# A change to a kernel

A Trainium2 kernel in raw Bass for eight cores. Each change is traced through the code before it is run; then its result is given, and at the end why.

## The inputs

From the reference program:

~~~python
kernel_name = 'mk_seq_preln_d1_jaxref_1024_1d2050'
def setup_inputs(seed: int = 0):
    np.random.seed(seed)
    _w = jnp.asarray
    def _L0_attn_setup():
        import jax, jax.numpy as jnp
        import numpy as np
        import math
        from functools import partial
        N_HEAD = 16
        CHUNK = 64
        key = jax.random.key(seed)
        ks = jax.random.split(key, 5)
        B, T, D = (4, 4096, 1024)
        s = 0.02
        return {'x': jax.random.normal(ks[0], (B, T, D), jnp.float32), 'Wq': jax.random.normal(ks[1], (D, D), jnp.float32) * s, 'Wk': jax.random.normal(ks[2], (D, D), jnp.float32) * s, 'Wv': jax.random.normal(ks[3], (D, D), jnp.float32) * s, 'Wo': jax.random.normal(ks[4], (D, D), jnp.float32) * s, 'alpha_raw': jnp.zeros((1, N_HEAD, 1, 1), jnp.float32), 'beta_raw': jnp.zeros((1, N_HEAD, 1, 1), jnp.float32)}
    _L0_attn_in = _L0_attn_setup()
    def _L0_ffn_setup():
        import jax, jax.numpy as jnp
        import numpy as np
        DM, NE, ES, ESZ = (1024, 16, 4, 64)
        BATCH, SEQ = (8, 2048)
        key = jax.random.key(seed)
        k = jax.random.split(key, 5)
        scale = 0.02
        return {'x': jax.random.normal(k[0], (BATCH, SEQ, DM), dtype=jnp.float32), 'controller': jax.random.normal(k[1], (DM, NE, ES), dtype=jnp.float32) * scale, 'f1': jax.random.normal(k[2], (DM, NE, ES, ESZ), dtype=jnp.float32) * scale, 'f2': jax.random.normal(k[3], (NE, ES, ESZ, DM), dtype=jnp.float32) * scale, 'bias': jax.random.normal(k[4], (NE, ES, ESZ), dtype=jnp.float32) * scale}
    _L0_ffn_in = _L0_ffn_setup()
    _d = {
        "L0_attn_x": _L0_attn_in["x"],
        "L0_attn_Wq": _L0_attn_in["Wq"],
        "L0_attn_Wk": _L0_attn_in["Wk"],
        "L0_attn_Wv": _L0_attn_in["Wv"],
        "L0_attn_Wo": _L0_attn_in["Wo"],
        "L0_attn_alpha_raw": _L0_attn_in["alpha_raw"],
        "L0_attn_beta_raw": _L0_attn_in["beta_raw"],
        "L0_ffn_controller": _L0_ffn_in["controller"],
        "L0_ffn_f1": _L0_ffn_in["f1"],
        "L0_ffn_f2": _L0_ffn_in["f2"],
        "L0_ffn_bias": _L0_ffn_in["bias"],
    }
    _x0 = _d["L0_attn_x"]
    _d["L0_attn_x"] = jax.random.normal(jax.random.fold_in(jax.random.key(seed), 1), (16, 2048, 1024), dtype=_x0.dtype)
    del _x0
    return _d
~~~

## The kernel

This version passes the check below. Parts that the changes do not touch are left out, as marked.

~~~python
import numpy as np
from contextlib import ExitStack
import concourse.bass as bass
import concourse.mybir as mybir
from concourse.bass_utils import run_bass_kernel_spmd
F32 = mybir.dt.float32
BF16 = mybir.dt.bfloat16
AF = mybir.ActivationFunctionType
ALU = mybir.AluOpType
AX = mybir.AxisListType.X
NCORE = 8
TC = 4096
D = 1024
NH = 16
NT = 32
NCONST = 16 * 15
PREP = 13
NY = 6
NR = 9
class Signal:
    def __init__(self, sem):
        self.sem = sem
        self.n = 0
    def on(self, ins, by=1):
        ins.then_inc(self.sem, by)
        self.n += by
        return self.n
def hrow(h):
    return (h % 2) * 8 + h // 2
def build_nc():
    nc = bass.Bass("TRN2", target_bir_lowering=False)
    ap = {}
    def din(name, shape):
        ap[name] = nc.dram_tensor(name, shape, F32, kind="ExternalInput").ap()
        return ap[name]
# ... lines 36 to 40 left out
    ctrl_h = din("ctrl", [D, 64])
    f1_h = din("f1w", [4096, D])
    f2_h = din("f2w", [4096, D])
    bias_h = din("bias", [128, 32])
    araw_h = din("araw", [128, 8])
    braw_h = din("braw", [128, 8])
    ident_h = din("ident", [128, 128])
    maskj_h = din("maskj", [64, 64])
    masklo_h = din("masklo", [64, 64])
# ... lines 50 to 52 left out
    out_h = nc.dram_tensor("out", [TC, D], F32, kind="ExternalOutput").ap()
    x1_d = nc.dram_tensor("x1d", [TC, D], BF16, kind="Internal").ap()
    f1_d = nc.dram_tensor("f1d", [4096, D], BF16, kind="Internal").ap()
    f2_d = nc.dram_tensor("f2d", [4096, D], BF16, kind="Internal").ap()
    with ExitStack() as ctx:
        def sb(stack, name, shape, dt=BF16):
            return stack.enter_context(nc.sbuf_tensor(name, shape, dt))
        def ps(stack, name, shape, dt=F32):
            return stack.enter_context(nc.psum_tensor(name, shape, dt))
        def sem(name):
            return ctx.enter_context(nc.semaphore(name))
        ident_bf = sb(ctx, "ident_bf", [128, 128])
        ones1 = sb(ctx, "ones1", [1, 128], F32)
        cst = sb(ctx, "cst", [128, 4], F32)
        tie_sb = sb(ctx, "tie_sb", [1, 128], F32)
        ctrl_sb = sb(ctx, "ctrl_sb", [128, 512])
        bias_sb = sb(ctx, "bias_sb", [128, 32], F32)
        gmask_sb = sb(ctx, "gmask_sb", [128, 8])
        phase_a(nc, ctx, sb, ps, sem, locals())
        phase_b(nc, ctx, sb, ps, sem, locals())
    return nc
def phase_a(nc, ctx, sb, ps, sem, env):
    x_h, x1_d = env["x_h"], env["x1_d"]
    wq_h, wk_h, wv_h, wo_h = env["wq_h"], env["wk_h"], env["wv_h"], env["wo_h"]
    ident_bf, cst, ones1 = env["ident_bf"], env["cst"], env["ones1"]
    tie_sb, ctrl_sb, bias_sb, gmask_sb = env["tie_sb"], env["ctrl_sb"], env["bias_sb"], env["gmask_sb"]
    f1_d, f2_d, f1_h, f2_h = env["f1_d"], env["f2_d"], env["f1_h"], env["f2_h"]
    s_const = sem("s_const")
    s_wk = sem("s_wk")
    s_wv = sem("s_wv")
    s_wq = sem("s_wq")
    s_wo = sem("s_wo")
    s_x = [sem(f"s_xin{b}") for b in range(3)]
    s_xr = [sem(f"s_xres{b}") for b in range(2)]
    s_x1st = [sem(f"s_x1st{b}") for b in range(2)]
    s_cast = sem("s_cast")
    s_prep = sem("s_prep")
    s_esig = sem("s_esig")
    s_stat = sem("s_stat")
    s_ln = sem("s_ln")
# ... lines 93 to 112 left out
    s_pa = sem("s_pa")
    s_a = sem("s_a")
    s_ai = sem("s_ai")
    s_pb = sem("s_pb")
# ... lines 117 to 128 left out
    s_ptm = sem("s_ptm")
    s_pden = sem("s_pden")
    s_lden = sem("s_lden")
    s_rec = sem("s_rec")
    s_pn = sem("s_pn")
# ... lines 134 to 138 left out
    with ExitStack() as pa:
# ... lines 140 to 145 left out
        mj = sb(pa, "mj", [128, 64])
        eye2 = sb(pa, "eye2", [128, 64])
        onesblk = sb(pa, "onesblk", [128, 128])
        ab_sb = sb(pa, "ab_sb", [128, 16], F32)
        nega = sb(pa, "nega", [128, 8], F32)
        b01 = sb(pa, "b01", [128, 8], F32)
        x_sb = [sb(pa, f"x{b}", [128, 1024], F32) for b in range(3)]
        xr_sb = [sb(pa, f"xr{b}", [128, 1024], F32) for b in range(2)]
# ... lines 154 to 168 left out
        A = [sb(pa, f"A{k}", [128, 1024]) for k in range(5)]
        AI = [sb(pa, f"AI{k}", [128, 1024]) for k in range(6)]
        B = [sb(pa, f"B{k}", [128, 1024]) for k in range(5)]
        W = [sb(pa, f"W{k}", [128, 1024]) for k in range(2)]
        Wf = sb(pa, "Wf", [128, 1024])
        RHS = sb(pa, "RHS", [128, 1024])
# ... lines 175 to 177 left out
        PT = sb(pa, "PT", [128, 1024])
        rden = sb(pa, "rden", [128, 1024], F32)
        Pn = sb(pa, "Pn", [128, 1024])
        o_fm = sb(pa, "o_fm", [128, 1024])
# ... lines 182 to 185 left out
        psW = ps(pa, "psW", [128, 1024])
        psY = ps(pa, "psY", [128, 1024])
        psT = psD0[:, :].bitcast(BF16)
        def heads(ap):
            return ap.rearrange("p (h c) -> p h c", c=64)
        def by_mask(m):
            return m[:, :].unsqueeze(1).broadcast_to([128, 16, 64])
        def home(h, s, k):
            return s if h % 2 == 0 or k % 2 == 0 else 1 - s
        def sync(y):
            def load_x(t):
                y.dma_start(out=x_sb[t % 3][0:64, :], in_=x_h[t * 64:t * 64 + 64, :]).then_inc(s_x[t % 3], 16)
                y.dma_start(out=x_sb[t % 3][64:128, :],
                            in_=x_h[2048 + t * 64:2048 + t * 64 + 64, :]).then_inc(s_x[t % 3], 16)
            def load_xr(t):
                y.dma_start(out=xr_sb[t % 2][0:64, :], in_=x_h[t * 64:t * 64 + 64, :]).then_inc(s_xr[t % 2], 16)
                y.dma_start(out=xr_sb[t % 2][64:128, :],
                            in_=x_h[2048 + t * 64:2048 + t * 64 + 64, :]).then_inc(s_xr[t % 2], 16)
            def store_x1(t):
                y.wait_ge(s_x1, 2 * t + 2)
                y.dma_start(out=x1_d[t * 128:t * 128 + 128, :], in_=x1_sb[t % 2][:]).then_inc(s_x1st[t % 2], 16)
            load_x(0)
            load_x(1)
            load_x(2)
            load_xr(0)
            load_xr(1)
            for i in range(-2, NT + 3):
                if i + 5 < NT:
                    y.wait_ge(s_xn, i + 3)
                    load_x(i + 5)
                if 0 <= i - 3 < NT:
                    store_x1(i - 3)
                    if i - 1 < NT:
                        load_xr(i - 1)
            y.wait_ge(s_x1st[0], 16 * (NT // 2))
            y.wait_ge(s_x1st[1], 16 * (NT // 2))
        def pool(g):
            g.dma_start(out=ident_bf[:], in_=env["ident_h"]).then_inc(s_const, 16)
            for w_sb, w_h, s_land in ((wk_sb, wk_h, s_wk),):
                g.dma_start(out=w_sb[:, :].rearrange("p (c n) -> p c n", c=8),
                            in_=w_h.rearrange("(c p) n -> p c n", p=128)).then_inc(s_land, 16)
            g.dma_start(out=ab_sb[:, 0:8], in_=env["araw_h"]).then_inc(s_const, 16)
            g.dma_start(out=ab_sb[:, 8:16], in_=env["braw_h"]).then_inc(s_const, 16)
            for m_sb, m_h in ((mj, env["maskj_h"]), (mlo, env["masklo_h"]), (mup, env["maskup_h"]),
                              (eye2, env["ident_h"][0:64, 0:64])):
                g.dma_start(out=m_sb[0:64, :], in_=m_h).then_inc(s_const, 16)
                g.dma_start(out=m_sb[64:128, :], in_=m_h).then_inc(s_const, 16)
            g.dma_start(out=tie_sb[:], in_=env["tie_h"]).then_inc(s_const, 16)
            g.dma_start(out=ctrl_sb[:, :].rearrange("p (c n) -> p c n", c=8),
                        in_=env["ctrl_h"].rearrange("(c p) n -> p c n", p=128)).then_inc(s_const, 16)
            g.dma_start(out=bias_sb[:], in_=env["bias_h"]).then_inc(s_const, 16)
            g.dma_start(out=gmask_sb[:], in_=env["gmask_h"]).then_inc(s_const, 16)
            for w_sb, w_h, s_land in ((wv_sb, wv_h, s_wv), (wq_sb, wq_h, s_wq), (wo_sb, wo_h, s_wo)):
                g.dma_start(out=w_sb[:, :].rearrange("p (c n) -> p c n", c=8),
                            in_=w_h.rearrange("(c p) n -> p c n", p=128)).then_inc(s_land, 16)
            g.wait_ge(s_const, NCONST)
            g.wait_ge(s_prep, PREP)
            for i in range(0, NT + 3):
                u, e = i - 2, i - 3
                if i < 32:
                    c_h, c_d, r = (f1_h, f1_d, i // 2 * 256) if i % 2 == 0 else (f2_h, f2_d, i // 2 * 256)
                    g.dma_start(out=c_d[r:r + 256, :], in_=c_h[r:r + 256, :]).then_inc(s_cast, 16)
                if i < NT:
                    g.wait_ge(s_kraw, 2 * i + 2)
                    g.tensor_tensor(sq_sb[:], kraw[:], kraw[:], ALU.mult).then_inc(s_sq, 1)
                if 0 <= e < NT - 1:
                    g.wait_ge(s_m, e + 1)
                    g.tensor_tensor(Ms_sb[:, :].rearrange("p (s a c) -> p s a c", s=2, a=8),
                                    M_sb[:, :].rearrange("p (s a c) -> p s a c", s=2, a=8),
                                    b01[:, :].unsqueeze(1).unsqueeze(3).broadcast_to([128, 2, 8, 64]),
                                    ALU.mult).then_inc(s_ms, 1)
                if 0 <= u < NT:
                    g.wait_ge(s_exp, u + 1)
                    g.tensor_tensor(heads(PT[:, :]), heads(PT[:, :]), by_mask(mj), ALU.mult).then_inc(s_ptm, 1)
                if i < NT:
                    g.wait_ge(s_kss, i + 1)
                    g.tensor_scalar_max(kss[:], kss[:], 1e-24).then_inc(s_kmax, 1)
                    g.wait_ge(s_rk, 2 * i + 2)
                    g.tensor_tensor(heads(k_tm[i % 3][:, :]), heads(kraw[:, :]),
                                    rk[:, :].unsqueeze(2).broadcast_to([128, 16, 64]), ALU.mult).then_inc(s_ktm, 1)
                if 0 <= i - 1 < NT:
                    g.wait_ge(s_g, i)
                    g.tensor_tensor(heads(A[0][:, :]), heads(g_sb[:, :]), by_mask(mlo), ALU.mult).then_inc(s_mask, 1)
                if 0 <= u < NT:
                    g.wait_ge(s_rec, u + 1)
                    g.tensor_tensor(Pn[:], PT[:], rden[:], ALU.mult).then_inc(s_pn, 1)
                if 0 <= i - 1 < NT:
                    g.tensor_tensor(heads(B[0][:, :]), heads(g_sb[:, :]), by_mask(mup), ALU.mult).then_inc(s_mask, 1)
                if i < NT:
                    g.wait_ge(s_kfm, i + 1)
                    g.tensor_tensor(ka_fm[i % 3][:, :].rearrange("p (a t) -> p a t", a=8),
                                    k_fm[i % 3][:, :].rearrange("p (a t) -> p a t", a=8),
                                    nega[:, :].unsqueeze(2).broadcast_to([128, 8, 128]), ALU.mult).then_inc(s_ka, 1)
            g.wait_ge(s_cast, 16 * 32)
        def act(s):
            def ln_steps(t):
                s.wait_ge(s_stat, 3 * t + 3)
                s.activation(rstd[:, 0:1], mv[:, 1:2], AF.Ln, bias=cst[:, 0:1]).then_inc(s_ln, 1)
                s.wait_ge(s_ln, 2 * t + 1)
                s.activation(rstd[:, 1:2], rstd[:, 0:1], AF.Exp, scale=-0.5).then_inc(s_ln, 1)
            def power_a(u, k):
                s.wait_ge(s_pa, 5 * u + k)
                s.copy(A[k][:], psX[:, 0:1024]).then_inc(s_a, 1)
            def power_b(u, k):
                s.wait_ge(s_pb, 4 * u + k)
                s.copy(B[k][:], psX[:, 0:1024]).then_inc(s_b, 1)
            def k_half(i, hf):
                s.wait_ge(s_pk, 2 * i + hf + 1)
                s.copy(kraw[:, hf * 512:hf * 512 + 512], (psD0, psD1)[hf][:, :]).then_inc(s_kraw, 1)
            def v_half(i, hf):
                s.wait_ge(s_pv, 2 * i + hf + 1)
                s.copy(v_tm[i % 3][:, hf * 512:hf * 512 + 512], (psD0, psD1)[hf][:, :]).then_inc(s_v, 1)
            def q_half(i, hf):
                s.wait_ge(s_pq, 2 * i + hf + 1)
                s.copy(q_fm[i % 3][:, hf * 512:hf * 512 + 512], (psD0, psD1)[hf][:, :]).then_inc(s_q, 1)
            s.wait_ge(s_const, NCONST)
            s.activation(ab_sb[:, :], ab_sb[:, :], AF.Exp, scale=-1.0).then_inc(s_esig, 1)
            s.wait_ge(s_prep, PREP)
            ln_steps(0)
            for i in range(-1, NT + 3):
                u = i - 2
                proj = 0 <= i < NT
                solve = 0 <= u < NT
                if proj:
                    k_half(i, 0)
                if solve:
                    power_a(u, 1)
                if proj:
                    k_half(i, 1)
                if solve:
                    power_b(u, 1)
                if proj:
                    v_half(i, 0)
                if solve:
                    power_a(u, 2)
                    power_b(u, 2)
                if proj:
                    v_half(i, 1)
                if solve:
                    power_a(u, 3)
                    s.wait_ge(s_psc, u + 1)
                    s.activation(PT[:], psY[:, 0:1024], AF.Exp, scale=0.125).then_inc(s_exp, 1)
                if proj:
                    s.wait_ge(s_kmax, i + 1)
                    s.activation(rk[:], kss[:], AF.Ln).then_inc(s_rk, 1)
                    s.wait_ge(s_rk, 2 * i + 1)
                    s.activation(rk[:], rk[:], AF.Exp, scale=-0.5).then_inc(s_rk, 1)
                    q_half(i, 0)
                if solve:
                    power_b(u, 3)
                if i + 2 < NT:
                    ln_steps(i + 2)
                if proj:
                    q_half(i, 1)
                if 0 <= i - 1 < NT:
                    s.wait_ge(s_pg, i)
                    s.copy(g_sb[:], psX[:, 0:1024]).then_inc(s_g, 1)
                if solve:
                    s.wait_ge(s_pden, u + 1)
                    s.activation(rden[:], psY[:, 0:1024], AF.Ln).then_inc(s_lden, 1)
                    s.wait_ge(s_lden, u + 1)
                    s.activation(rden[:], rden[:], AF.Exp, scale=-1.0).then_inc(s_rec, 1)
                    power_a(u, 4)
                    power_b(u, 4)
                    s.wait_ge(s_po, u + 1)
                    s.copy(o_fm[:, :].rearrange("p (a s c) -> p s a c", a=8, s=2),
                           psY[:, 0:1024].rearrange("p (s a c) -> p s a c", s=2, a=8)).then_inc(s_o, 1)
        def pe(t):
            def k_half(i, hf):
                if hf == 0:
                    t.wait_ge(s_xfm, i + 1)
                    if i > 0:
                        t.wait_ge(s_kfm, i)
                else:
                    if i > 0:
                        t.wait_ge(s_q, 2 * i)
# ... lines 362 to 368 left out
            def v_part(i, hf, lo, hi):
                if lo == 0:
                    t.wait_ge(s_kraw, 2 * i + hf + 1)
                for kc in range(lo, hi):
                    ins = t.matmul((psD0, psD1)[hf][:, :], xn_fm[i % 2][:, kc * 128:(kc + 1) * 128],
                                   wv_sb[:, kc * 1024 + hf * 512:kc * 1024 + hf * 512 + 512],
                                   start=(kc == 0), stop=(kc == 7))
                if hi == 8:
                    ins.then_inc(s_pv, 1)
            def x_turn(i):
                t.wait_ge(s_xn, i + 1)
                if i > 0:
                    t.wait_ge(s_v, 2 * i - 1)
                for kc in range(8):
                    ins = t.transpose(psT[:, kc * 128:(kc + 1) * 128], xn_tm[:, kc * 128:(kc + 1) * 128], ident_bf[:])
                ins.then_inc(s_tx, 1)
            def q_half(i, hf):
                if hf == 1:
                    t.wait_ge(s_v, 2 * i + 2)
                elif i + 1 < NT:
                    t.wait_ge(s_xfm, i + 2)
                else:
                    t.wait_ge(s_v, 2 * i + 1)
                for oc in range(4 * hf, 4 * hf + 4):
                    for kc in range(8):
                        ins = t.matmul((psD0, psD1)[hf][:, (oc % 4) * 128:(oc % 4) * 128 + 128],
                                       wq_sb[:, kc * 1024 + oc * 128:kc * 1024 + oc * 128 + 128],
                                       xn_fm[i % 2][:, kc * 128:(kc + 1) * 128],
                                       start=(kc == 0), stop=(kc == 7))
                ins.then_inc(s_pq, 1)
            def k_turn(i):
                t.wait_ge(s_ktm, i + 1)
                t.wait_ge(s_q, 2 * i + 1)
                if i > 2:
                    t.wait_ge(s_x1, 2 * (i - 3) + 1)
                for oc in range(8):
                    ins = t.transpose(psT[:, oc * 128:(oc + 1) * 128], k_tm[i % 3][:, oc * 128:(oc + 1) * 128],
                                      ident_bf[:])
                ins.then_inc(s_tk, 1)
            def wo_part(e, hf, lo, hi):
                if lo == 0:
                    t.wait_ge(s_o, e + 1)
                    if e + 3 < NT:
                        t.wait_ge(s_q, 2 * (e + 3) + hf + 1)
                    else:
                        t.wait_ge(s_kfm, NT)
                        t.wait_ge(s_x1, 2 * e)
# ... lines 416 to 419 left out
                if hi == 8:
                    ins.then_inc(s_pwo, 1)
            def gram(j):
                t.wait_ge(s_ka, j + 1)
                if j > 0:
                    t.wait_ge(s_b, 4 * (j - 1) + 3)
                for h in range(NH):
                    r, hr = (h % 2) * 64, hrow(h)
                    for s in range(2):
                        c = (h // 2) * 128 + s * 64
                        ins = t.matmul(psX[s * 64:s * 64 + 64, hr * 64:hr * 64 + 64],
                                       ka_fm[j % 3][r:r + 64, c:c + 64], k_fm[j % 3][r:r + 64, c:c + 64],
                                       start=True, stop=True, tile_position=(r, s * 64))
                ins.then_inc(s_pg, 1)
            def power(u, k, left, right, width, s_done):
                for h in range(NH):
                    hr = hrow(h)
                    for s in range(2):
                        r, c = home(h, s, k) * 64, home(h, s, k + 1) * 64
                        ins = t.matmul(psX[c:c + 64, hr * 64:hr * 64 + width],
                                       left[k][r:r + 64, hr * 64:hr * 64 + 64],
                                       right[k][r:r + 64, hr * 64:hr * 64 + width],
                                       start=True, stop=True, tile_position=(r, c))
                ins.then_inc(s_done, 1)
            def power_a(u, k):
                if k == 1:
                    t.wait_ge(s_mask, 2 * u + 2)
                    if u > 0:
                        t.wait_ge(s_ai, 6 * u)
                else:
                    t.wait_ge(s_b, 4 * u + k - 1)
                if k == 4 and u + 1 < NT:
                    t.wait_ge(s_g, u + 2)
                power(u, k - 1, B, A, 32 if k == 5 else 64, s_pa)
            def power_b(u, k):
                t.wait_ge(s_a, 4 * u + k)
                power(u, k - 1, A, B, 64, s_pb)
            def factor(u, k):
                if 6 * u + k > 0:
                    t.wait_ge(s_w, 6 * u + k)
                t.wait_ge(s_ai, 6 * u + k + 1)
                for h in range(NH):
                    hr = hrow(h)
                    for s in range(2):
                        r, c = home(h, s, k) * 64, home(h, s, k + 1) * 64
                        w_old = (k_tm[u % 3][r:r + 64, h * 64:h * 64 + 64] if k == 0
                                 else W[(k + 1) % 2][r:r + 64, hr * 64:hr * 64 + 64])
                        ins = t.matmul(psW[c:c + 64, hr * 64:hr * 64 + 64], AI[k][r:r + 64, hr * 64:hr * 64 + 64], w_old,
                                       start=True, stop=True, tile_position=(r, c))
                ins.then_inc(s_pw, 1)
            def state_h(e):
# ... lines 471 to 473 left out
                for h in range(NH):
                    p, hr = (h % 2) * 64, hrow(h)
                    for s in range(2):
                        c = s * 512 + (h // 2) * 64
                        ins = t.matmul(psY[p:p + 64, c:c + 64], Wf[s * 64:s * 64 + 64, hr * 64:hr * 64 + 64],
                                       RHS[s * 64:s * 64 + 64, hr * 64:hr * 64 + 64],
                                       start=True, stop=True, tile_position=(s * 64, p))
                ins.then_inc(s_ph, 1)
            def state_m(e):
                t.wait_ge(s_h, e + 1)
                for h in range(NH):
                    p, hr = (h % 2) * 64, hrow(h)
                    for s in range(2):
                        c = s * 512 + (h // 2) * 64
                        ins = t.matmul(psY[p:p + 64, c:c + 64], RHS[s * 64:s * 64 + 64, hr * 64:hr * 64 + 64],
                                       Wf[s * 64:s * 64 + 64, hr * 64:hr * 64 + 64],
                                       start=True, stop=True, tile_position=(s * 64, p))
                ins.then_inc(s_pm, 1)
            def k_by_h(u):
# ... lines 493 to 496 left out
                for h in range(NH):
                    r, hr = (h % 2) * 64, hrow(h)
                    for s in range(2):
                        c = (h // 2) * 128 + s * 64
                        sc = s * 512 + (h // 2) * 64
                        ins = t.matmul(psY[s * 64:s * 64 + 64, hr * 64:hr * 64 + 64], ka_fm[u % 3][r:r + 64, c:c + 64],
                                       H_sb[r:r + 64, sc:sc + 64],
                                       start=True, stop=True, tile_position=(r, s * 64))
                ins.then_inc(s_pkh, 1)
            def scores(u):
                t.wait_ge(s_rhs, u + 1)
                t.wait_ge(s_q, 2 * u + 2)
                for h in range(NH):
                    r, hr = (h % 2) * 64, hrow(h)
                    for s in range(2):
                        c = (h // 2) * 128 + s * 64
                        ins = t.matmul(psY[s * 64:s * 64 + 64, hr * 64:hr * 64 + 64], k_fm[u % 3][r:r + 64, c:c + 64],
                                       q_fm[u % 3][r:r + 64, c:c + 64],
                                       start=True, stop=True, tile_position=(r, s * 64))
                ins.then_inc(s_psc, 1)
            def row_sums(u):
                t.wait_ge(s_ptm, u + 1)
                for hf in range(2):
                    ins = t.matmul(psY[:, hf * 512:hf * 512 + 512], onesblk[:], PT[:, hf * 512:hf * 512 + 512],
                                   start=True, stop=True)
                ins.then_inc(s_pden, 1)
            def o_value(u, s, h):
                p, hr = (h % 2) * 64, hrow(h)
                c = s * 512 + (h // 2) * 64
                return t.matmul(psY[p:p + 64, c:c + 64], v_tm[u % 3][s * 64:s * 64 + 64, h * 64:h * 64 + 64],
                                Pn[s * 64:s * 64 + 64, hr * 64:hr * 64 + 64],
                                start=False, stop=True, tile_position=(s * 64, p), skip_group_check=True)
            def queries(u):
                t.wait_ge(s_lden, u + 1)
                if u > 0:
                    t.wait_ge(s_ms, u)
                for s in range(2):
                    for h in range(NH):
                        p = (h % 2) * 64
                        c = s * 512 + (h // 2) * 64
                        qc = (h // 2) * 128 + s * 64
                        ins = t.matmul(psY[p:p + 64, c:c + 64], Ms_sb[p:p + 64, c:c + 64],
                                       q_fm[u % 3][p:p + 64, qc:qc + 64],
                                       start=(h < 2), stop=False, tile_position=(p, p), skip_group_check=True)
                ins.then_inc(s_pqm, 1)
            def values(u):
                t.wait_ge(s_pn, u + 1)
                t.wait_ge(s_pqm, u + 1)
                for h in range(NH):
                    o_value(u, 0, h)
                    ins = o_value(u, 1, h)
                ins.then_inc(s_po, 1)
            for i in range(-1, NT + 3):
                u, e = i - 2, i - 3
                proj = 0 <= i < NT
                solve = 0 <= u < NT
                ends = 0 <= e < NT
                if i == 0:
                    t.wait_ge(s_wk, 16)
                if proj:
                    k_half(i, 0)
                if solve:
                    power_a(u, 1)
                if ends:
                    factor(e, 5)
                if proj:
                    k_half(i, 1)
                if solve:
                    power_b(u, 1)
                    factor(u, 0)
# ... lines 567 to 570 left out
                if proj:
                    v_part(i, 0, 0, 8)
                if solve:
                    power_a(u, 2)
                    factor(u, 1)
# ... lines 576 to 579 left out
                if i + 1 < NT:
                    x_turn(i + 1)
                if solve:
                    power_b(u, 2)
                    k_by_h(u)
                if proj:
                    v_part(i, 1, 4, 8)
                if solve:
                    power_a(u, 3)
                    factor(u, 2)
                    scores(u)
                if i == 0:
                    t.wait_ge(s_wq, 16)
                if proj:
                    q_half(i, 0)
                if solve:
                    power_b(u, 3)
                if proj:
                    q_half(i, 1)
                if 0 <= i - 1 < NT:
                    gram(i - 1)
                if solve:
                    factor(u, 3)
                    row_sums(u)
                if i == 3:
                    t.wait_ge(s_wo, 16)
                if ends:
                    wo_part(e, 0, 0, 8)
                if solve:
                    power_a(u, 4)
                if ends:
                    wo_part(e, 1, 0, 4)
                if proj:
                    k_turn(i)
                if solve:
                    power_b(u, 4)
                    queries(u)
                if ends:
                    wo_part(e, 1, 4, 8)
                if solve:
                    power_a(u, 5)
                    factor(u, 4)
                    values(u)
        def dve(v):
            def stats(t):
                xt = x_sb[t % 3]
                v.wait_ge(s_x[t % 3], 32 * (t // 3 + 1))
                if t > 0:
                    v.wait_ge(s_ln, 2 * t)
                v.bn_stats(bst[:, 0:6], xt[:, 0:512]).then_inc(s_stat, 1)
                v.bn_stats(bst[:, 6:12], xt[:, 512:1024]).then_inc(s_stat, 1)
                v.wait_ge(s_stat, 3 * t + 2)
                v.bn_aggr(mv[:, 0:2], bst[:, 0:12]).then_inc(s_stat, 1)
            def normal(t):
                v.wait_ge(s_ln, 2 * t + 2)
                if t > 0:
                    v.wait_ge(s_tx, t)
                v.tensor_scalar(xn_tm[:], x_sb[t % 3][:], mv[:, 0:1], rstd[:, 1:2],
                                ALU.subtract, ALU.mult).then_inc(s_xn, 1)
            def plus_eye(u, k):
                if k == 0:
                    v.wait_ge(s_mask, 2 * u + 1)
                else:
                    v.wait_ge(s_a, 4 * u + k)
                v.tensor_tensor(heads(AI[k][:, :]), heads(A[k][:, :]), by_mask(eye2), ALU.add).then_inc(s_ai, 1)
            def factor(u, k):
                v.wait_ge(s_pw, 6 * u + k + 1)
                v.tensor_copy((Wf if k == 5 else W[k % 2])[:], psW[:, 0:1024]).then_inc(s_w, 1)
            def x1_half(e, hf):
                if hf == 0:
                    v.wait_ge(s_xr[e % 2], 32 * (e // 2 + 1))
                    if e > 1:
                        v.wait_ge(s_x1st[e % 2], 16 * (e // 2))
                v.wait_ge(s_pwo, 2 * e + hf + 1)
                v.tensor_add(x1_sb[e % 2][:, hf * 512:hf * 512 + 512], xr_sb[e % 2][:, hf * 512:hf * 512 + 512],
                             (psD0, psD1)[hf][:, :]).then_inc(s_x1, 1)
            prep = Signal(s_prep)
            prep.on(v.memset(ones1[:], 1.0))
            prep.on(v.memset(cst[:, 0:1], 1e-5))
            prep.on(v.memset(onesblk[:], 0.0))
            prep.on(v.memset(H_sb[:], 0.0))
            prep.on(v.memset(M_sb[:], 0.0))
            zero = prep.on(v.memset(Ms_sb[:], 0.0))
            v.wait_ge(s_prep, zero)
            prep.on(v.memset(onesblk[0:64, 0:64], 1.0))
            prep.on(v.memset(onesblk[64:128, 64:128], 1.0))
            v.wait_ge(s_esig, 1)
            plus = prep.on(v.tensor_scalar_add(ab_sb[:, :], ab_sb[:, :], 1.0))
            v.wait_ge(s_prep, plus)
            sig = prep.on(v.reciprocal(ab_sb[:, :], ab_sb[:, :]))
            v.wait_ge(s_prep, sig)
            prep.on(v.tensor_scalar_mul(nega[:], ab_sb[:, 0:8], -0.5))
            prep.on(v.tensor_scalar_mul(b01[:], ab_sb[:, 8:16], 0.2))
            v.wait_ge(s_const, NCONST)
            prep.on(v.tensor_copy(heads(AI[5][:, :]), by_mask(eye2)))
            assert prep.n == PREP
            stats(0)
            normal(0)
            for i in range(-1, NT + 3):
                u, e = i - 2, i - 3
                proj = 0 <= i < NT
                solve = 0 <= u < NT
                ends = 0 <= e < NT
                if ends:
                    factor(e, 5)
                if solve:
                    plus_eye(u, 0)
                    plus_eye(u, 1)
                    factor(u, 0)
                if ends:
                    v.wait_ge(s_ph, e + 1)
                    v.tensor_add(H_sb[:], H_sb[:], psY[:, 0:1024]).then_inc(s_h, 1)
                if solve:
                    factor(u, 1)
                if ends:
                    v.wait_ge(s_pm, e + 1)
                    if e > 0:
                        v.wait_ge(s_ms, e)
                    v.tensor_add(M_sb[:], M_sb[:], psY[:, 0:1024]).then_inc(s_m, 1)
                if i + 1 < NT:
                    v.wait_ge(s_tx, i + 2)
                    v.tensor_copy(xn_fm[(i + 1) % 2][:], psT).then_inc(s_xfm, 1)
                if solve:
                    v.wait_ge(s_pkh, u + 1)
                    v.tensor_add(RHS[:, :].rearrange("p (b a c) -> p b a c", b=2, a=8),
                                 v_tm[u % 3][:, :].rearrange("p (a b c) -> p b a c", a=8, b=2),
                                 psY[:, 0:1024].rearrange("p (b a c) -> p b a c", b=2, a=8)).then_inc(s_rhs, 1)
                    plus_eye(u, 2)
                if i + 2 < NT:
                    stats(i + 2)
                if solve:
                    factor(u, 2)
                if proj:
                    v.wait_ge(s_sq, i + 1)
                    v.reduce_sum(kss[:, :].unsqueeze(2), heads(sq_sb[:, :]), axis=AX).then_inc(s_kss, 1)
                if solve:
                    plus_eye(u, 3)
                    factor(u, 3)
                if i + 2 < NT:
                    normal(i + 2)
                if ends:
                    x1_half(e, 0)
                if solve:
                    plus_eye(u, 4)
                if proj:
                    v.wait_ge(s_tk, i + 1)
                    v.tensor_copy(k_fm[i % 3][:], psT).then_inc(s_kfm, 1)
                if ends:
                    x1_half(e, 1)
                if solve:
                    v.wait_ge(s_pa, 5 * u + 5)
                    v.tensor_tensor(heads(AI[5][:, :])[:, :, 0:32], heads(psX[:, 0:1024])[:, :, 0:32],
                                    eye2[:, 0:32].unsqueeze(1).broadcast_to([128, 16, 32]), ALU.add).then_inc(s_ai, 1)
                    factor(u, 4)
        with nc.Block() as block:
# ... lines 735 to 739 left out
def phase_b(nc, ctx, sb, ps, sem, env):
    x1_d, out_h = env["x1_d"], env["out_h"]
    f1_d, f2_d = env["f1_d"], env["f2_d"]
    ident_bf, ones1, cst = env["ident_bf"], env["ones1"], env["cst"]
    tie_sb, ctrl_sb, bias_sb, gmask_sb = env["tie_sb"], env["ctrl_sb"], env["bias_sb"], env["gmask_sb"]
    s_x = [sem(f"b_x{b}") for b in range(NY)]
    s_stat = sem("b_stat")
# ... lines 747 to 774 left out
    with ExitStack() as pb:
        R = sb(pb, "R", [128, 65536])
# ... lines 777 to 788 left out
        P = [ps(pb, f"P{b}", [128, 1024]) for b in range(4)]
# ... lines 790 to 802 left out
        def place(e):
            return R6[:, e // 16, :, :, e % 16, :]
        def blocks(ap):
            return ap[:, 0:1024].rearrange("p (c l g) -> p c l g", c=8, l=16)
        def chosen(ap):
            return ap.rearrange("p (k r) -> p k r", k=4)
        def gather_place(n, c):
            return R6[:, :, c, n % 16, :, :].rearrange("p k e g -> p k (e g)")
        def w1(m):
            return ring[:, (m % NR) * 2048:(m % NR) * 2048 + 1024]
        def w2(m):
            return ring[:, (m % NR) * 2048 + 1024:(m % NR) * 2048 + 2048]
        def out_ps(m, j):
            return P[(2 * m + j) % 3]
        def sync(y):
            def load_y(n):
                if n >= NY:
                    y.wait_ge(s_pg, 8 * (n - NY + 1))
                y.dma_start(out=y_sb[n % NY][:], in_=x1_d[n * 128:n * 128 + 128, :]).then_inc(s_x[n % NY], 16)
            def load_pair(m):
                p = m % 32
                if m >= NR:
                    y.wait_ge(s_pf2, 2 * (m - NR + 1))
                y.dma_start(out=w1(m), in_=f1_d[p * 128:p * 128 + 128, :]).then_inc(s_w[m % NR], 16)
                y.dma_start(out=w2(m), in_=f2_d[p * 128:p * 128 + 128, :]).then_inc(s_w[m % NR], 16)
            def load_xs(n):
                if n % 16 >= 3:
                    y.wait_ge(s_outf, n - 2)
                y.dma_start(out=xs_sb[n % 3], in_=x1_d[n * 128:n * 128 + 128, :]).then_inc(s_xs[n % 3], 16)
            def store(n):
                y.wait_ge(s_outf, n + 1)
                y.dma_start(out=out_h[n * 64:n * 64 + 64, :], in_=outf_sb[n % 2][0:64, :]).then_inc(s_out[n % 2], 16)
                y.dma_start(out=out_h[2048 + n * 64:2048 + n * 64 + 64, :],
                            in_=outf_sb[n % 2][64:128, :]).then_inc(s_out[n % 2], 16)
# ... lines 837 to 857 left out
        def pool(g):
            def select(n):
                g.wait_ge(s_permT, n + 1)
                if n > 1:
                    g.wait_ge(s_pg, 8 * (n - 1))
                    g.wait_ge(s_tps, n - 1)
                g.tensor_tensor(psel_sb[n % 2][:, :].rearrange("p (e g) -> p e g", g=8),
                                permT_sb[:, :].unsqueeze(2).broadcast_to([128, 64, 8]),
                                gmask_sb[:, :].unsqueeze(1).broadcast_to([128, 64, 8]),
                                ALU.mult).then_inc(s_psel, 1)
            for half in range(2):
                for j in range(16):
                    select(16 * half + j)
        def act(s):
            def ln_steps(n):
                b = n % 2
                s.wait_ge(s_stat, 3 * n + 3)
                if n > 1:
                    s.wait_ge(s_y, n - 1)
                s.activation(rstd[b][:, 0:1], mv[b][:, 1:2], AF.Ln, bias=cst[:, 0:1]).then_inc(s_ln, 1)
                s.wait_ge(s_ln, 2 * n + 1)
                s.activation(rstd[b][:, 1:2], rstd[b][:, 0:1], AF.Exp, scale=-0.5).then_inc(s_ln, 1)
            def gathered(n, c):
                s.wait_ge(s_pg, 8 * n + c + 1)
                s.copy(gather_place(n, c), chosen(gath[c % 4])).then_inc(s_ga, 1)
            def relu(m):
                s.wait_ge(s_pf1, m + 1)
                if m > 1:
                    s.wait_ge(s_pf2, 2 * (m - 1))
                s.activation(inner_sb[m % 2][:], psF[m % 2], AF.Relu,
                             bias=bias_sb[:, m % 32:m % 32 + 1]).then_inc(s_relu, 1)
            for half in range(2):
                ln_steps(16 * half)
                ln_steps(16 * half + 1)
                if half > 0:
                    s.wait_ge(s_pt, 64 * half)
                for j in range(-2, 17):
                    if 0 <= j - 1 < 16:
                        for c in range(3):
                            gathered(16 * half + j - 1, c)
                    if j + 4 < 16:
                        ln_steps(16 * half + j + 4)
                    if 0 <= j - 1 < 16:
                        for c in range(3, 7):
                            gathered(16 * half + j - 1, c)
                relu(32 * half)
                for p in range(32):
                    m = 32 * half + p
                    if p + 1 < 32:
                        relu(m + 1)
                    s.wait_ge(s_pf2, 2 * m + 2)
                    s.copy(place(2 * p + 1), blocks(out_ps(m, 1))).then_inc(s_ia, 1)
                for tl in range(16):
                    n = 16 * half + tl
                    for k in (1, 3):
                        s.wait_ge(s_pt, 4 * n + k + 1)
                        s.copy(rows_sb[k], rows_ps[k]).then_inc(s_sa, 1)
        def pe(t):
            def y_turn(n):
                t.wait_ge(s_y, n + 1)
                if n > 0:
                    t.wait_ge(s_yf, n)
                for c in range(8):
                    ins = t.transpose(psYT[:, c * 128:(c + 1) * 128], y_sb[n % NY][:, c * 128:(c + 1) * 128], ident_bf[:])
                ins.then_inc(s_ty, 1)
            def logits(n):
                t.wait_ge(s_yf, n + 1)
                if n > 0:
                    t.wait_ge(s_perm, n)
                for c in range(8):
                    t.matmul(psL, ctrl_sb[:, c * 64:(c + 1) * 64], yf_sb[n % 2][:, c * 128:(c + 1) * 128],
                             start=(c == 0), stop=False)
                t.matmul(psL, ones1[:, 0:64], tie_sb[:, 0:128], start=False, stop=True).then_inc(s_log, 1)
            def perm_turn(n):
                t.wait_ge(s_perm, n + 1)
                if n > 0:
                    t.wait_ge(s_permT, n)
                t.transpose(psPT, perm_sb[:], ident_bf[0:64, 0:64]).then_inc(s_tp, 1)
            def psel_turn(n):
                if n > 0:
                    t.wait_ge(s_pselT, n)
                for k in range(4):
                    ins = t.transpose(psST[:, k * 128:(k + 1) * 128], psel_sb[n % 2][:, k * 128:(k + 1) * 128],
                                      ident_bf[:])
                ins.then_inc(s_tps, 1)
            def gather(n, c):
                if c > 3:
                    t.wait_ge(s_ga, 7 * n + c - 3)
                elif n > 0 and c < 3:
                    t.wait_ge(s_ga, 7 * (n - 1) + c + 5)
                elif n > 0:
                    t.wait_ge(s_gv, n)
                t.matmul(gath[c % 4], y_sb[n % NY][:, c * 128:(c + 1) * 128], psel_sb[n % 2][:],
                         start=True, stop=True).then_inc(s_pg, 1)
            def layer1(m):
                t.wait_ge(s_w[m % NR], 32 * (m // NR + 1))
                if m > 1:
                    t.wait_ge(s_relu, m - 1)
                for c in range(8):
                    for j in range(2):
                        ins = t.matmul(psF[m % 2][j * 64:j * 64 + 64, :],
                                       w1(m)[:, c * 128 + j * 64:c * 128 + j * 64 + 64],
                                       place(2 * (m % 32) + j)[:, c, :, :],
                                       start=(c == 0), stop=(c == 7), tile_position=(0, j * 64))
                ins.then_inc(s_pf1, 1)
# ... lines 963 to 976 left out
            def rows(n, k):
                if n % 16 > 0:
                    if k % 2 == 0:
                        t.wait_ge(s_sv, 2 * (n - 1) + k // 2 + 1)
                    else:
                        t.wait_ge(s_sa, 2 * (n - 1) + k // 2 + 1)
                for c in range(8):
                    ins = t.transpose(rows_ps[k][:, c * 128:(c + 1) * 128],
                                      R6[:, k, c, n % 16, :, :].rearrange("p e g -> p (e g)"), ident_bf[:])
                ins.then_inc(s_pt, 1)
            def scatter(n, k):
                if k % 2 == 0:
                    t.wait_ge(s_sv, 2 * n + k // 2 + 1)
                else:
                    t.wait_ge(s_sa, 2 * n + k // 2 + 1)
                if k == 0 and n > 1:
# ... lines 993 to 1041 left out
        def dve(v):
            def stats(n):
                v.wait_ge(s_x[n % NY], 16 * (n // NY + 1))
                if n > 0:
                    v.wait_ge(s_stat, 3 * n)
                if n > 1:
                    v.wait_ge(s_ln, 2 * n - 2)
                v.bn_stats(bst[:, 0:6], y_sb[n % NY][:, 0:512]).then_inc(s_stat, 1)
                v.bn_stats(bst[:, 6:12], y_sb[n % NY][:, 512:1024]).then_inc(s_stat, 1)
                v.wait_ge(s_stat, 3 * n + 2)
                v.bn_aggr(mv[n % 2][:, 0:2], bst[:, 0:12]).then_inc(s_stat, 1)
            def norm(n):
                v.wait_ge(s_ln, 2 * n + 2)
                v.tensor_scalar(y_sb[n % NY][:], y_sb[n % NY][:], mv[n % 2][:, 0:1], rstd[n % 2][:, 1:2],
                                ALU.subtract, ALU.mult).then_inc(s_y, 1)
            def add_x1(n):
                v.wait_ge(s_psc, n + 1)
                v.wait_ge(s_xs[n % 3], 16 * (n // 3 + 1))
                if n > 1:
                    v.wait_ge(s_out[n % 2], 32 * (n // 2))
                v.tensor_add(outf_sb[n % 2], xs_sb[n % 3], P[n % 2][:, 0:1024]).then_inc(s_outf, 1)
# ... lines 1063 to 1116 left out
def _consts():
    ident = np.eye(128, dtype=np.float32)
    maskj = np.triu(np.ones((64, 64), np.float32))
    masklo = np.tril(np.ones((64, 64), np.float32), -1)
    maskup = np.triu(np.ones((64, 64), np.float32), 1)
    tie = np.tile(np.linspace(0.0, 1e-6, 16, dtype=np.float32), 8)[None, :]
    gmask = (np.arange(128)[:, None] // 16 == np.arange(8)[None, :]).astype(np.float32)
    return ident, maskj, masklo, maskup, tie, gmask
def _by_parity(raw):
    r = np.asarray(raw, np.float32).reshape(8, 2)
    return np.ascontiguousarray(np.repeat(r.T, 64, axis=0))
# ... lines 1128 to 1157 left out
~~~

## The check

Each version is built for the chip and then run in the instruction-level simulator with its race detector on. The run must end, and the outputs must be finite and agree with the reference within bounds. A version can fail by a data race, a semaphore race, a deadlock, NaN or inf, wrong values, a read of memory that it has not written, or a refusal by the build. The simulator fills memory that was never written with NaN and refuses most reads of bytes that still belong to an earlier tile.

## Change 1, to the kernel above

~~~diff
--- before.py
+++ after.py
@@ -13,7 +13,7 @@
 D = 1024
 NH = 16
 NT = 32
-NCONST = 16 * 15
+NCONST = 16 * 14
 PREP = 13
 NY = 6
 NR = 9
@@ -77,6 +77,7 @@
     ident_bf, cst, ones1 = env["ident_bf"], env["cst"], env["ones1"]
     tie_sb, ctrl_sb, bias_sb, gmask_sb = env["tie_sb"], env["ctrl_sb"], env["bias_sb"], env["gmask_sb"]
     f1_d, f2_d, f1_h, f2_h = env["f1_d"], env["f2_d"], env["f1_h"], env["f2_h"]
+    s_ident = sem("s_ident")
     s_const = sem("s_const")
     s_wk = sem("s_wk")
     s_wv = sem("s_wv")
@@ -207,20 +208,19 @@
             load_x(0)
             load_x(1)
             load_x(2)
-            load_xr(0)
-            load_xr(1)
             for i in range(-2, NT + 3):
+                if 0 <= i - 2 < NT:
+                    y.wait_ge(s_a, 4 * (i - 2) + 2)
+                    load_xr(i - 2)
                 if i + 5 < NT:
                     y.wait_ge(s_xn, i + 3)
                     load_x(i + 5)
                 if 0 <= i - 3 < NT:
                     store_x1(i - 3)
-                    if i - 1 < NT:
-                        load_xr(i - 1)
             y.wait_ge(s_x1st[0], 16 * (NT // 2))
             y.wait_ge(s_x1st[1], 16 * (NT // 2))
         def pool(g):
-            g.dma_start(out=ident_bf[:], in_=env["ident_h"]).then_inc(s_const, 16)
+            g.dma_start(out=ident_bf[:], in_=env["ident_h"]).then_inc(s_ident, 16)
             for w_sb, w_h, s_land in ((wk_sb, wk_h, s_wk),):
                 g.dma_start(out=w_sb[:, :].rearrange("p (c n) -> p c n", c=8),
                             in_=w_h.rearrange("(c p) n -> p c n", p=128)).then_inc(s_land, 16)
@@ -242,9 +242,6 @@
             g.wait_ge(s_prep, PREP)
             for i in range(0, NT + 3):
                 u, e = i - 2, i - 3
-                if i < 32:
-                    c_h, c_d, r = (f1_h, f1_d, i // 2 * 256) if i % 2 == 0 else (f2_h, f2_d, i // 2 * 256)
-                    g.dma_start(out=c_d[r:r + 256, :], in_=c_h[r:r + 256, :]).then_inc(s_cast, 16)
                 if i < NT:
                     g.wait_ge(s_kraw, 2 * i + 2)
                     g.tensor_tensor(sq_sb[:], kraw[:], kraw[:], ALU.mult).then_inc(s_sq, 1)
@@ -257,6 +254,8 @@
                 if 0 <= u < NT:
                     g.wait_ge(s_exp, u + 1)
                     g.tensor_tensor(heads(PT[:, :]), heads(PT[:, :]), by_mask(mj), ALU.mult).then_inc(s_ptm, 1)
+                    g.dma_start(out=f1_d[u * 128:u * 128 + 128, :],
+                                in_=f1_h[u * 128:u * 128 + 128, :]).then_inc(s_cast, 16)
                 if i < NT:
                     g.wait_ge(s_kss, i + 1)
                     g.tensor_scalar_max(kss[:], kss[:], 1e-24).then_inc(s_kmax, 1)
@@ -269,6 +268,8 @@
                 if 0 <= u < NT:
                     g.wait_ge(s_rec, u + 1)
                     g.tensor_tensor(Pn[:], PT[:], rden[:], ALU.mult).then_inc(s_pn, 1)
+                    g.dma_start(out=f2_d[u * 128:u * 128 + 128, :],
+                                in_=f2_h[u * 128:u * 128 + 128, :]).then_inc(s_cast, 16)
                 if 0 <= i - 1 < NT:
                     g.tensor_tensor(heads(B[0][:, :]), heads(g_sb[:, :]), by_mask(mup), ALU.mult).then_inc(s_mask, 1)
                 if i < NT:
@@ -276,7 +277,7 @@
                     g.tensor_tensor(ka_fm[i % 3][:, :].rearrange("p (a t) -> p a t", a=8),
                                     k_fm[i % 3][:, :].rearrange("p (a t) -> p a t", a=8),
                                     nega[:, :].unsqueeze(2).broadcast_to([128, 8, 128]), ALU.mult).then_inc(s_ka, 1)
-            g.wait_ge(s_cast, 16 * 32)
+            g.wait_ge(s_cast, 16 * 64)
         def act(s):
             def ln_steps(t):
                 s.wait_ge(s_stat, 3 * t + 3)
@@ -298,10 +299,11 @@
             def q_half(i, hf):
                 s.wait_ge(s_pq, 2 * i + hf + 1)
                 s.copy(q_fm[i % 3][:, hf * 512:hf * 512 + 512], (psD0, psD1)[hf][:, :]).then_inc(s_q, 1)
+            s.wait_ge(s_prep, 2)
+            ln_steps(0)
             s.wait_ge(s_const, NCONST)
             s.activation(ab_sb[:, :], ab_sb[:, :], AF.Exp, scale=-1.0).then_inc(s_esig, 1)
             s.wait_ge(s_prep, PREP)
-            ln_steps(0)
             for i in range(-1, NT + 3):
                 u = i - 2
                 proj = 0 <= i < NT
@@ -337,12 +339,13 @@
                     ln_steps(i + 2)
                 if proj:
                     q_half(i, 1)
+                if solve:
+                    s.wait_ge(s_pden, u + 1)
+                    s.activation(rden[:], psY[:, 0:1024], AF.Ln).then_inc(s_lden, 1)
                 if 0 <= i - 1 < NT:
                     s.wait_ge(s_pg, i)
                     s.copy(g_sb[:], psX[:, 0:1024]).then_inc(s_g, 1)
                 if solve:
-                    s.wait_ge(s_pden, u + 1)
-                    s.activation(rden[:], psY[:, 0:1024], AF.Ln).then_inc(s_lden, 1)
                     s.wait_ge(s_lden, u + 1)
                     s.activation(rden[:], rden[:], AF.Exp, scale=-1.0).then_inc(s_rec, 1)
                     power_a(u, 4)
@@ -546,6 +549,7 @@
                     o_value(u, 0, h)
                     ins = o_value(u, 1, h)
                 ins.then_inc(s_po, 1)
+            t.wait_ge(s_ident, 16)
             for i in range(-1, NT + 3):
                 u, e = i - 2, i - 3
                 proj = 0 <= i < NT
@@ -596,11 +600,11 @@
                     power_b(u, 3)
                 if proj:
                     q_half(i, 1)
+                if solve:
+                    factor(u, 3)
+                    row_sums(u)
                 if 0 <= i - 1 < NT:
                     gram(i - 1)
-                if solve:
-                    factor(u, 3)
-                    row_sums(u)
                 if i == 3:
                     t.wait_ge(s_wo, 16)
                 if ends:
@@ -656,6 +660,8 @@
             prep = Signal(s_prep)
             prep.on(v.memset(ones1[:], 1.0))
             prep.on(v.memset(cst[:, 0:1], 1e-5))
+            stats(0)
+            normal(0)
             prep.on(v.memset(onesblk[:], 0.0))
             prep.on(v.memset(H_sb[:], 0.0))
             prep.on(v.memset(M_sb[:], 0.0))
@@ -663,18 +669,6 @@
             v.wait_ge(s_prep, zero)
             prep.on(v.memset(onesblk[0:64, 0:64], 1.0))
             prep.on(v.memset(onesblk[64:128, 64:128], 1.0))
-            v.wait_ge(s_esig, 1)
-            plus = prep.on(v.tensor_scalar_add(ab_sb[:, :], ab_sb[:, :], 1.0))
-            v.wait_ge(s_prep, plus)
-            sig = prep.on(v.reciprocal(ab_sb[:, :], ab_sb[:, :]))
-            v.wait_ge(s_prep, sig)
-            prep.on(v.tensor_scalar_mul(nega[:], ab_sb[:, 0:8], -0.5))
-            prep.on(v.tensor_scalar_mul(b01[:], ab_sb[:, 8:16], 0.2))
-            v.wait_ge(s_const, NCONST)
-            prep.on(v.tensor_copy(heads(AI[5][:, :]), by_mask(eye2)))
-            assert prep.n == PREP
-            stats(0)
-            normal(0)
             for i in range(-1, NT + 3):
                 u, e = i - 2, i - 3
                 proj = 0 <= i < NT
@@ -696,6 +690,8 @@
                     if e > 0:
                         v.wait_ge(s_ms, e)
                     v.tensor_add(M_sb[:], M_sb[:], psY[:, 0:1024]).then_inc(s_m, 1)
+                if solve:
+                    plus_eye(u, 2)
                 if i + 1 < NT:
                     v.wait_ge(s_tx, i + 2)
                     v.tensor_copy(xn_fm[(i + 1) % 2][:], psT).then_inc(s_xfm, 1)
@@ -704,7 +700,6 @@
                     v.tensor_add(RHS[:, :].rearrange("p (b a c) -> p b a c", b=2, a=8),
                                  v_tm[u % 3][:, :].rearrange("p (a b c) -> p b a c", a=8, b=2),
                                  psY[:, 0:1024].rearrange("p (b a c) -> p b a c", b=2, a=8)).then_inc(s_rhs, 1)
-                    plus_eye(u, 2)
                 if i + 2 < NT:
                     stats(i + 2)
                 if solve:
@@ -717,6 +712,17 @@
                     factor(u, 3)
                 if i + 2 < NT:
                     normal(i + 2)
+                if i == -1:
+                    v.wait_ge(s_esig, 1)
+                    plus = prep.on(v.tensor_scalar_add(ab_sb[:, :], ab_sb[:, :], 1.0))
+                    v.wait_ge(s_prep, plus)
+                    sig = prep.on(v.reciprocal(ab_sb[:, :], ab_sb[:, :]))
+                    v.wait_ge(s_prep, sig)
+                    prep.on(v.tensor_scalar_mul(nega[:], ab_sb[:, 0:8], -0.5))
+                    prep.on(v.tensor_scalar_mul(b01[:], ab_sb[:, 8:16], 0.2))
+                    v.wait_ge(s_const, NCONST)
+                    prep.on(v.tensor_copy(heads(AI[5][:, :]), by_mask(eye2)))
+                    assert prep.n == PREP
                 if ends:
                     x1_half(e, 0)
                 if solve:
~~~

### Trace

1. The hunks, in order.
 - `NCONST` goes from 16 * 15 to 16 * 14.
 - A new semaphore `s_ident` is made in phase A.
 - In sync, `load_xr` moves to iteration `i`, for tile `i - 2`, behind `s_a`; the two early loads go.
 - In pool, the identity DMA now signals `s_ident`.
 - In pool, the f1/f2 casts change from 32 DMAs of 256 rows to 64 of 128 rows, placed after the `PT` mask and after `Pn`; the last wait becomes 16 * 64.
 - In act, `ln_steps(0)` moves in front of the `s_const` wait, behind `s.wait_ge(s_prep, 2)`; the Ln of `rden` moves before the `g_sb` copy.
 - In pe, a wait on `s_ident` precedes the loop, and `factor(u, 3)` and `row_sums(u)` move before `gram(i - 1)`.
 - In dve, `stats(0)` and `normal(0)` move after the second memset; the five sigmoid, `nega`, `b01` and `AI[5]` steps move into trip `i == -1`, after `normal(i + 2)`; `plus_eye(u, 2)` moves before the `xn_fm` copy.

2. `NCONST`. The DMAs left on `s_const` are araw and braw (2), four masks in two halves (8), tie, ctrl, bias and gmask (4). That is 14, so 224 = 16 * 14 is the full count. Every wait on `s_const` asks for all of it, so no partial count is relied on.

3. `s_ident`. Who reads `ident_bf`? Transposes on pe, all after `t.wait_ge(s_ident, 16)` in program order. One DMA raises it to 16, and the Trainium skill's DMA page says the full 16 means all data landed. Phase B's pe uses it later still.

4. `load_xr(t)` with t = i - 2. Slot t % 2 was last read by `x1_half(t - 2)`. At iteration i - 1, sync ran `store_x1(i - 4)`, which is tile t - 2, behind `s_x1` >= 2(t - 2) + 2, so both halves had been added. For t = 0 and 1 the slots are fresh. At i = 2 the wait is `s_a` >= 2, which act's `power_a(0, 2)` meets in its own trip 2. The reader `x1_half(t)` waits 32 * (t // 2 + 1), two DMAs per tile, and tile t + 2 is loaded only after tile t is read. Order holds.

5. Casts. u runs 0 to 31, so rows u * 128 to u * 128 + 127 cover 4096 of each matrix. 32 + 32 = 64 increments of 16 match `16 * 64`. DRAM destinations are disjoint.

6. pe and act around `gram`. In pe the order is now `factor(u, 3)`, `row_sums(u)`, `gram(i - 1)`; in act the Ln of `rden` (after `s_pden`), then the `g_sb` copy (after `s_pg`). The two orders agree. `gram(j)` with j = u + 1 waits `s_b` >= 4u + 3, so `psX` has been copied out before it is overwritten. `row_sums` needs `s_ptm`, which pool raises after `s_exp`, and act raises that earlier in the same trip. `factor(u, 3)` needs `s_ai` 6u + 4, from `plus_eye(u, 3)`, which needs `s_a` 4u + 3, also earlier. No circle shows here.

7. `plus_eye(u, 2)` earlier. It waits `s_a` >= 4u + 2, from act's `power_a(u, 2)`, whose pe part is issued before `x_turn(i + 1)`. dve's `s_ai` numbering keeps order 0, 1, 2, 3. pe does not need the `xn_fm` copy before that point of the trip. This move closes.

8. dve start. `ones1` and `cst` bring `s_prep` to 2. `stats(0)` waits `s_x[0]` >= 32, which sync's first load gives, and raises `s_stat` to 3. `normal(0)` waits `s_ln` >= 2. act: `s.wait_ge(s_prep, 2)` is met, `ln_steps(0)` waits `s_stat` >= 3, reads `cst[:, 0:1]` already written, and raises `s_ln` to 2. `normal(0)` then runs and `s_xn` is 1. The remaining memsets are onesblk, H, M, Ms and two onesblk blocks, so `s_prep` reaches 8.

9. act after that. It waits `s_const` 224, runs the Exp on `ab_sb`, sets `s_esig` to 1, and meets `s.wait_ge(s_prep, PREP)` with PREP = 13. Who supplies numbers 9 to 13? plus, sig, `nega`, `b01` and the `AI[5]` copy: five, all now in dve's trip i = -1.

10. dve's trip i = -1 (u = -3, e = -4, no proj). First the `xn_fm` copy waits `s_tx` >= 1: pe runs `x_turn(0)` behind `s_ident` and `s_xn` >= 1, so this passes. Then `stats(1)`: `s_x[1]` >= 32, `s_ln` >= 2, both met; `s_stat` becomes 6. Then `normal(1)`, which begins `v.wait_ge(s_ln, 2 * t + 2)`, that is `s_ln` >= 4.

11. Does anything bring `s_ln` from 2 to 4 before act's PREP wait? `s_ln` is raised only in `ln_steps`. `ln_steps(1)` is called by `if i + 2 < NT: ln_steps(i + 2)` in act's trip i = -1, which stands after `s.wait_ge(s_prep, PREP)`. So act holds at `s_prep` = 8 wanting 13, and dve holds at `s_ln` = 2 wanting 4. The five steps that would raise `s_prep` stand behind `normal(1)` in dve's own stream. Each waits for the other.

12. Could another engine break it? Every `prep.on` is on dve, and `s_prep` is raised through `Signal` there alone. pool waits at `g.wait_ge(s_prep, PREP)` too. pe goes on to `k_half(0, 0)`, whose left-out lines raise neither semaphore's known producer. sync waits for `s_xn` >= 2 at i = -1, which `normal(1)` would give. All stop.

13. Is anything unsafe before the stop? `load_x(3)` into `x_sb[0]` waits `s_xn` >= 1, after `normal(0)` read it. `bst` is rewritten by `stats(1)` only after `s_ln` >= 2, and `mv` also after `s_tx` >= 1, which follows `normal(0)`'s read of it. `xn_tm` is written once. The act read and write of `ab_sb` follows its landing. Nothing races in this prefix.

14. Weighing: the circle between act's `s_prep` wait and dve's `normal(1)` does not depend on timing; it is met on every schedule, in the first trip, before any output is stored. Expected outcome: the run halts with act, dve and pool waiting for ever.

Verdict before the run: it deadlocks (chance of passing: 2 in 100).

### Result

The version deadlocked.

~~~text
DeadlockException: Deadlock detected!
simulate(): machine quiescent with 5 timeline(s) still parked — deadlock:
  Core 0: DVE waits for ACT, ACT waits for DVE.
  Core 0: DVE is stuck at I-30911 (EventSemaphore, just before kernel.py:641): s_ln (Sem117) is 2 and must be >= 4. ACT I-942 (Activation, kernel.py:284) would add 1, but comes 2 instructions after I-940, where ACT is stuck; 61 more instructions would add to it.
  Core 0: ACT is stuck at I-940 (EventSemaphore, just before kernel.py:284): s_prep (Sem114) is 8 and must be >= 13. DVE I-30915 (TensorScalarPtr, kernel.py:717) would add 1, but comes 4 instructions after I-30911, where DVE is stuck; 4 more instructions would add to it.
  Core 0: PL is stuck at I-66 (EventSemaphore, just before kernel.py:247): s_prep (Sem114) is 8 and must be >= 13. DVE I-30915 (TensorScalarPtr, kernel.py:717) would add 1, but comes 4 instructions after I-30911, where DVE is stuck; 4 more instructions would add to it.
  Core 0: SP is stuck at I-685 (EventSemaphore, just before kernel.py:198): s_xn (Sem118) is 1 and must be >= 2. DVE I-30913 (TensorScalarPtr, kernel.py:641) would add 1, but comes 2 instructions after I-30911, where DVE is stuck; 30 more instructions would add to it.
  Core 0: PE is stuck at I-2440 (EventSemaphore, just before kernel.py:376): s_kraw (Sem124) is 0 and must be >= 1. ACT I-946 (TensorCopy, kernel.py:295) would add 1, but comes 6 instructions after I-940, where ACT is stuck; 63 more instructions would add to it.
~~~

## Trying a fix

Step 11 found it. ACT at `s_prep` 8 of 13 is `s.wait_ge(s_prep, PREP)`, in front of `ln_steps(1)`; DVE at `s_ln` 2 of 4 is `normal(1)`, in front of the five late `prep.on` steps. PL, SP and PE only follow.

~~~diff
--- before.py
+++ after.py
@@ -304,7 +304,8 @@
             s.wait_ge(s_const, NCONST)
             s.activation(ab_sb[:, :], ab_sb[:, :], AF.Exp, scale=-1.0).then_inc(s_esig, 1)
-            s.wait_ge(s_prep, PREP)
             for i in range(-1, NT + 3):
                 u = i - 2
+                if i == 0:
+                    s.wait_ge(s_prep, PREP)
                 proj = 0 <= i < NT
                 solve = 0 <= u < NT
~~~

In trip -1 act runs only `ln_steps(1)`, whose `cst` is covered by `s_prep` 2. It brings `s_ln` to 4, `normal(1)` passes, and dve raises `s_prep` from 8 to 13 before act needs it in trip 0. No count changes. The risk is a later fault in the moved `load_xr`, casts or `gram`, hidden until now; their waits and left-out lines show no second circle. Chance of passing: 89 in 100.

The patched version passed the check.

The pass confirms that ACT can take its `s_prep` wait in trip 0; the patched version was not run on a chip. It cures the circle and adds no order. ACT's `s_const` wait and Exp still precede `ln_steps(1)`, so `normal(1)` still waits for the constants. The forecast's "left-out lines show no second circle" was a guess at unseen lines. No other printed place needs this mend.

## Why change 1 failed

The rule comes from the code: each stream runs in order, so a wait blocks the increments behind it. In the passing kernel all prep increments came before `stats(0)`, so DVE reached `normal(1)` with ACT already free to go on. A chip would hang too (not run): the Trainium skill's page on debugging hangs names unsatisfiable semaphore waits as a cause.

The trace in hindsight. The trace's forecast was right, by the real cause. Steps 9 to 11 decided it and hold. Step 12 leaned on left-out lines of `k_half`; the result settles that, with PE already past it at the wait for `s_kraw`. Step 14 lists act, dve and pool only, while the message shows all five parked, as step 12 had said. The edits that steps 4 to 7 closed lie beyond the halt, so the failing run did not reach their main loop work; the patched version passed with them unchanged.

To carry over. When setup steps move later in one engine's stream, list every wait, at any count, that needs their increments, and check that no engine holding at such a wait still owes a signal, directly or through another engine, to something the moved steps now stand behind.
